# A change to a kernel

A Trainium2 kernel in Tile for eight cores. Each change is traced through the code before it is run; then its result is given, and at the end why.

## The inputs

From the reference program:

~~~python
kernel_name = 'mk_vit_tower_d1_tok_img1024_r4_f1b3a9'
~~~

The reference program's inputs, by name, type and shape, before any split over the cores:

~~~text
x: bfloat16 [32, 3, 96, 96]
L0_tok_W: bfloat16 [256, 768]
L0_tok_b: bfloat16 [256]
L0_tok_class_token: bfloat16 [1, 1, 256]
L0_tok_pos_embedding: bfloat16 [1, 37, 256]
L0_attn_ln1_w: bfloat16 [256]
L0_attn_ln1_b: bfloat16 [256]
L0_attn_q_w: bfloat16 [256, 256]
L0_attn_q_b: bfloat16 [256]
L0_attn_k_w: bfloat16 [256, 256]
L0_attn_k_b: bfloat16 [256]
L0_attn_v_w: bfloat16 [256, 256]
L0_attn_v_b: bfloat16 [256]
L0_attn_o_w: bfloat16 [256, 256]
L0_attn_o_b: bfloat16 [256]
L0_attn_ln2_w: bfloat16 [256]
L0_attn_ln2_b: bfloat16 [256]
L0_attn_fc_w: bfloat16 [1024, 256]
L0_attn_fc_b: bfloat16 [1024]
L0_attn_proj_w: bfloat16 [256, 1024]
L0_attn_proj_b: bfloat16 [256]
L0_ffn_gate_w: bfloat16 [16, 256]
L0_ffn_Wg: bfloat16 [16, 1024, 256]
L0_ffn_Wu: bfloat16 [16, 1024, 256]
L0_ffn_Wd: bfloat16 [16, 256, 1024]
L0_ffn_Sg: bfloat16 [512, 256]
L0_ffn_Su: bfloat16 [512, 256]
L0_ffn_Sd: bfloat16 [256, 512]
~~~

## The kernel

This version passes the check below.

~~~python
from concourse import mybir
import concourse.bass as bass
BF = mybir.dt.bfloat16
F32 = mybir.dt.float32
I32 = mybir.dt.int32
ALU = mybir.AluOpType
AF = mybir.ActivationFunctionType
ET = mybir.EngineType
AX = mybir.AxisListType.X
EPS = 1e-5
ALL = [list(range(8))]
LNEXP = "natural_log_exp_and_others"
GELU = "gelu_and_others"
def input_shard_spec():
    r = ("core_a", "core_b", "hbm")
    return {
        "x": (r, None, None, None),
        "L0_ffn_Wg": (r, None, None),
        "L0_ffn_Wu": (r, None, None),
        "L0_ffn_Wd": (r, None, None),
    }
def kernel(tc, ins, outs):
    nc = tc.nc
    with tc.sbuf_pool(name="sb", bufs=1) as sb, tc.psum_pool(name="ps", bufs=1) as ps:
        with tc.manual_schedule(engines={ET.PE, ET.Activation, ET.DVE}):
            body(tc, nc, sb, ps, ins, outs)
def body(tc, nc, sb, ps, ins, outs):
    V, A, G, T = nc.vector, nc.scalar, nc.gpsimd, nc.tensor
    def ap(n):
        h = ins[n]
        return h[tuple(slice(None) for _ in h.shape)]
    def t(shape, dt, name):
        return sb.tile(shape, dt, name=name)
    cnt = [0]
    cur = []
    def open_m(name, bufs):
        cm = tc.psum_pool(name=name, bufs=1)
        cur[:] = [cm, cm.__enter__(), bufs]
    def close_m():
        cur[0].__exit__(None, None, None)
    def pm(name):
        cnt[0] += 1
        return cur[1].tile([128, 512], F32, name=f"{name}{cnt[0]}", tag="m", bufs=cur[2])
    open_m("ma", 5)
    def ptw():
        cnt[0] += 1
        return ps.tile([128, 1024], BF, name=f"tw{cnt[0]}", tag="tw", bufs=1)
    def pw():
        cnt[0] += 1
        return ps.tile([128, 1024], BF, name=f"w{cnt[0]}", tag="w", bufs=2)
    def mm(out, lhsT, rhs, start, stop):
        return T.matmul(out, lhsT=lhsT, rhs=rhs, start=start, stop=stop, skip_group_check=True)
    def act(out, in_, func, **kw):
        return A.activation(out=out, in_=in_, func=func, **kw)
    A.preload_act_table_set(LNEXP)
    wz = t([128, 512], BF, "wz")
    V.memset(wz[:], 0.0)
    def warm(n, tag="tw", bufs=None):
        cnt[0] += 1
        d = ps.tile([128, 512], F32, name=f"warm{cnt[0]}", tag=tag, bufs=1 if tag == "tw" else 2)
        for _ in range(n):
            mm(d[:], wz[:, 0:128], wz[:], True, True)
    def keep(z, n):
        for _ in range(n):
            mm(z[:], wz[:, 0:128], wz[:], False, False)
    idt = t([128, 128], BF, "idt")
    G.memset(idt[:], 0.0)
    G.affine_select(out=idt[:], in_=idt[:], pattern=[[-1, 128]], compare_op=ALU.not_equal, fill=1.0, base=0, channel_multiplier=1)
    psel = t([96, 6, 2, 32], BF, "psel")
    G.memset(psel[:], 0.0)
    for half in range(2):
        v = psel[:, :, half, half:32:2]
        G.affine_select(out=v, in_=v, pattern=[[-16, 6], [-1, 16]], compare_op=ALU.not_equal, fill=1.0, base=0, channel_multiplier=1)
    Pm = t([39, 148], BF, "Pm")
    G.memset(Pm[:], 0.0)
    G.affine_select(out=Pm[:, 0:144], in_=Pm[:, 0:144], pattern=[[0, 4], [-1, 36]], compare_op=ALU.not_equal, fill=1.0, base=-1, channel_multiplier=1)
    G.affine_select(out=Pm[:, 0:144], in_=Pm[:, 0:144], pattern=[[0, 144]], compare_op=ALU.not_equal, fill=1.0, base=-37, channel_multiplier=1)
    G.affine_select(out=Pm[:, 144:148], in_=Pm[:, 144:148], pattern=[[0, 4]], compare_op=ALU.not_equal, fill=1.0, base=0, channel_multiplier=1)
    G.affine_select(out=Pm[:, 144:148], in_=Pm[:, 144:148], pattern=[[0, 4]], compare_op=ALU.not_equal, fill=1.0, base=-38, channel_multiplier=1)
    ones1 = t([1, 160], BF, "ones1")
    V.memset(ones1[:], 1.0)
    epst = t([128, 2], F32, "epst")
    V.memset(epst[:, 0:1], EPS)
    V.memset(epst[:, 1:2], EPS * EPS)
    def nat(name):
        return sb.tile([128, 4096], BF, name=name, tag=name[:3], bufs=1)
    xr = t([96, 12, 96], BF, "xr")
    nc.sync.dma_start(out=xr[:], in_=ap("x").rearrange("b c h w -> h (b c) w"))
    Wn = t([128, 2, 768], BF, "Wn")
    nc.sync.dma_start(out=Wn[:], in_=ap("L0_tok_W").rearrange("(h d) k -> d h k", h=2))
    ld = lambda out, in_: nc.sync.dma_start(out=out, in_=in_)
    posb = t([39, 256], BF, "posb")
    ld(posb[0:37, :], ap("L0_tok_pos_embedding")[0])
    ld(posb[37:38, :], ap("L0_tok_b").unsqueeze(0))
    ld(posb[38:39, :], ap("L0_tok_class_token")[0])
    qkvn = t([128, 3, 2, 256], BF, "qkvn")
    bqkv = t([1, 768], BF, "bqkv")
    for i, n in enumerate("qkv"):
        ld(qkvn[:, i], ap(f"L0_attn_{n}_w").rearrange("(h d) k -> d h k", h=2))
    for i, n in enumerate("qkv"):
        ld(bqkv[0:1, i * 256:i * 256 + 256], ap(f"L0_attn_{n}_b").unsqueeze(0))
    lnv = t([8, 128], BF, "lnv")
    for i, n in enumerate(["ln1_w", "ln1_b", "ln2_w", "ln2_b"]):
        ld(lnv[2 * i:2 * i + 2, :], ap("L0_attn_" + n).rearrange("(h d) -> h d", h=2))
    on = t([128, 2, 256], BF, "on")
    ld(on[:], ap("L0_attn_o_w").rearrange("(h d) k -> d h k", h=2))
    fcn = t([128, 8, 256], BF, "fcn")
    ld(fcn[:], ap("L0_attn_fc_w").rearrange("(c d) k -> d c k", d=128))
    pjn = t([128, 2, 1024], BF, "pjn")
    ld(pjn[:], ap("L0_attn_proj_w").rearrange("(h d) k -> d h k", h=2))
    ob = t([1, 256], BF, "ob")
    ld(ob[:], ap("L0_attn_o_b").unsqueeze(0))
    fcb = t([1, 1024], BF, "fcb")
    ld(fcb[:], ap("L0_attn_fc_b").unsqueeze(0))
    pjb = t([1, 256], BF, "pjb")
    ld(pjb[:], ap("L0_attn_proj_b").unsqueeze(0))
    gan = t([16, 256], BF, "gan")
    ld(gan[:], ap("L0_ffn_gate_w"))
    Wgt, Wut = nat("Wgn"), nat("Wun")
    Wgn = Wgt[:].rearrange("p (e c k) -> p e c k", e=2, c=8)
    Wun = Wut[:].rearrange("p (e c k) -> p e c k", e=2, c=8)
    Wdn = t([128, 2, 2, 1024], BF, "Wdn")
    Sgn = t([128, 4, 256], BF, "Sgn")
    Sun = t([128, 4, 256], BF, "Sun")
    Sdn = t([128, 2, 512], BF, "Sdn")
    for e in range(2):
        nc.sync.dma_start(out=Wgn[:, e], in_=ap("L0_ffn_Wg")[e].rearrange("(c d) k -> d c k", d=128))
        nc.sync.dma_start(out=Wun[:, e], in_=ap("L0_ffn_Wu")[e].rearrange("(c d) k -> d c k", d=128))
    nc.sync.dma_start(out=Sgn[:], in_=ap("L0_ffn_Sg").rearrange("(c d) k -> d c k", d=128))
    nc.sync.dma_start(out=Sun[:], in_=ap("L0_ffn_Su").rearrange("(c d) k -> d c k", d=128))
    nc.sync.dma_start(out=Sdn[:], in_=ap("L0_ffn_Sd").rearrange("(h d) k -> d h k", h=2))
    for e in range(2):
        nc.sync.dma_start(out=Wdn[:, e], in_=ap("L0_ffn_Wd")[e].rearrange("(h d) k -> d h k", h=2))
    units = []
    def evac(i, out, in_):
        if i % 2 == 0:
            V.tensor_copy(out=out, in_=in_)
        else:
            A.copy(out=out, in_=in_)
    def queue(dst, blocks):
        for k in range(0, len(blocks), 4):
            units.append((dst, k * 128, blocks[k:k + 4]))
    def pmb():
        cnt[0] += 1
        return cur[1].tile([128, 1024], BF, name=f"mw{cnt[0]}", tag="m", bufs=cur[2])
    def bg_pe(n=2, pool=pw):
        pt = pool()
        todo = [units.pop(0) for _ in range(n)]
        for j, src in enumerate(b for u in todo for b in u[2]):
            T.transpose(pt[:, j * 128:j * 128 + 128], src, idt[:])
        return pt, todo
    def bg_ev(eng, work):
        pt, todo = work
        assert all(u[0] is todo[0][0] for u in todo)
        k, n = todo[0][1], 512 * len(todo)
        evac(eng, todo[0][0][:, k:k + n], pt[:, 0:n])
    def bg(eng, n=2):
        bg_ev(eng, bg_pe(n))
    woT = t([128, 2, 256], BF, "woT")
    fcT = t([128, 8, 2, 128], BF, "fcT")
    pjT = t([128, 8, 256], BF, "pjT")
    WgT = t([128, 2, 8, 2, 128], BF, "WgT")
    WuT = t([128, 2, 8, 2, 128], BF, "WuT")
    WdT = t([128, 2, 8, 256], BF, "WdT")
    SgT = t([128, 4, 2, 128], BF, "SgT")
    SuT = t([128, 4, 2, 128], BF, "SuT")
    SdT = t([128, 4, 256], BF, "SdT")
    queue(fcT[:].rearrange("p c k n -> p (c k n)"), [fcn[:, c, kh * 128:kh * 128 + 128] for c in range(8) for kh in range(2)])
    queue(woT[:].rearrange("p k n -> p (k n)"), [on[:, dh, kh * 128:kh * 128 + 128] for kh in range(2) for dh in range(2)])
    queue(pjT[:].rearrange("p c d -> p (c d)"), [pjn[:, dh, c * 128:c * 128 + 128] for c in range(8) for dh in range(2)])
    for e in range(2):
        for dst, src in ((WgT, Wgn), (WuT, Wun)):
            queue(dst[:, e].rearrange("p c k n -> p (c k n)"), [src[:, e, c, kh * 128:kh * 128 + 128] for c in range(8) for kh in range(2)])
    queue(SgT[:].rearrange("p c k n -> p (c k n)"), [Sgn[:, c, kh * 128:kh * 128 + 128] for c in range(4) for kh in range(2)])
    queue(SuT[:].rearrange("p c k n -> p (c k n)"), [Sun[:, c, kh * 128:kh * 128 + 128] for c in range(4) for kh in range(2)])
    queue(SdT[:].rearrange("p c d -> p (c d)"), [Sdn[:, dh, c * 128:c * 128 + 128] for c in range(4) for dh in range(2)])
    for e in range(2):
        queue(WdT[:, e].rearrange("p c d -> p (c d)"), [Wdn[:, e, dh, c * 128:c * 128 + 128] for c in range(8) for dh in range(2)])
    warm(8)
    xs = t([96, 8, 148], BF, "xs")
    Wr = t([128, 2, 8, 96], BF, "Wr")
    xps = [pm("xp")[0:96, 0:192] for _ in range(5)] + [ps.tile([128, 512], F32, name="xp5", tag="w", bufs=2)[0:96, 0:192]]
    xsv = xs[:, :, 0:144].rearrange("p q (b gh g) -> p gh b g q", b=4, gh=6)
    for gh in range(6):
        for half in range(2):
            for c in range(3):
                mm(xps[gh][32 * c:32 * c + 32, :].rearrange("p (b g q) -> p b g q", b=4, g=6), psel[:, gh, half],
                   xr[:].rearrange("h (b c) (g hf q) -> h c hf b g q", c=3, hf=2, q=8)[:, c, half], half == 0, half == 1)
        evac(gh, xsv[:, gh], xps[gh].rearrange("p (b g q) -> p b g q", b=4, g=6))
    warm(2)
    V.tensor_copy(out=Wr[:, 0], in_=Wn[:, 0].rearrange("d (p q) -> d q p", q=8))
    A.copy(out=Wr[:, 1], in_=Wn[:, 1].rearrange("d (p q) -> d q p", q=8))
    WT = t([96, 8, 256], BF, "WT")
    wts = [pw(), pw()] + [cur[1].tile([128, 1024], BF, name=f"wt{i}", tag="m", bufs=5) for i in range(2)]
    for k in range(4):
        for j in range(4):
            q, h = k * 2 + j // 2, j % 2
            T.transpose(wts[k][0:96, j * 128:(j + 1) * 128], Wr[:, h, q], idt[:])
        evac(k, WT[:, k * 2:k * 2 + 2].rearrange("p q d -> p (q d)"), wts[k][0:96, 0:512])
    wt4 = cur[1].tile([128, 1024], BF, name="wt4", tag="m", bufs=5)
    h0p = [pm("h0")[0:74, 0:256] for _ in range(2)]
    for g in range(2):
        mm(h0p[g], Pm[:, g * 74:g * 74 + 74], posb[:], True, False)
        n = 74 if g == 0 else 70
        for q in range(8):
            mm(h0p[g][0:n], xs[:, q, g * 74:g * 74 + n], WT[:, q], False, q == 7)
    wqkv = t([128, 2, 768], BF, "wqkv")
    wtl = []
    for i in range(3):
        pt = pw() if i < 2 else wt4
        wtl.append(pt)
        for kh in range(2):
            for dh in range(2):
                T.transpose(pt[:, kh * 256 + dh * 128:kh * 256 + dh * 128 + 128], qkvn[:, i, dh, kh * 128:kh * 128 + 128], idt[:])
    zA, zB = pm("zA"), pm("zB")
    pt = ptw()
    T.transpose(pt[:, 0:8], lnv[:], idt[0:8, 0:8])
    mm(zA[:], ones1[:, 0:128], bqkv[:, 0:512], True, False)
    for j in range(4):
        mm(zB[32 * j:32 * j + 32, :], ones1[:, 128:160], bqkv[:, 256:768], True, False)
    def stats(src, name):
        st = t([74, 2, 6], F32, name + "st")
        mv = t([74, 2, 2], F32, name + "mv")
        return st, mv
    def stat(src, st, mv, g):
        V.bn_stats(out=st[:, g], in_=src[g] if isinstance(src, list) else src[:, g])
        V.bn_aggr(out=mv[:, g], in_=st[:, g])
    lt = t([74, 2], F32, "lt")
    def rstd(mv, r, g, scale=1.0, bias=0):
        act(lt[:, g:g + 1], mv[:, g, 1:2], AF.Ln, scale=scale, bias=epst[0:74, bias:bias + 1])
        return act(r[:, g:g + 1], lt[:, g:g + 1], AF.Exp, scale=-0.5)
    def add_ln(x, a, b, st, mv, r):
        for g in range(2):
            V.tensor_tensor(out=x[:, g], in0=a[:, g], in1=b[g], op=ALU.add)
        for g in range(2):
            V.bn_stats(out=st[:, g], in_=x[:, g])
        for g in range(2):
            V.bn_aggr(out=mv[:, g], in_=st[:, g])
        act(lt[:], mv[:, :, 1], AF.Ln, scale=1.0, bias=epst[0:74, 0:1])
        act(r[:], lt[:], AF.Exp, scale=-0.5)
    st1, mv1 = stats(h0p, "l1")
    r1, r1x = t([74, 2], F32, "r1"), t([74, 2], F32, "r1x")
    xn = t([74, 2, 256], BF, "xn")
    h0 = t([74, 2, 256], F32, "h0")
    x1 = t([74, 2, 256], F32, "x1")
    for g in range(2):
        stat(h0p, st1, mv1, g)
        rstd(mv1, r1, g, 1.0 + EPS, 1)
    lnT = t([128, 8], F32, "lnT")
    V.tensor_copy(out=lnT[:], in_=pt[:, 0:8])
    def wq(i, eng):
        evac(eng, wqkv[:, :, i * 256:i * 256 + 256], wtl[i][:, 0:512].rearrange("p (k d) -> p k d", k=2))
    for g in range(2):
        V.tensor_scalar(out=xn[:, g], in0=h0p[g], scalar1=mv1[:, g, 0:1], scalar2=r1[:, g:g + 1], op0=ALU.subtract, op1=ALU.mult)
    wq(2, 1)
    wq(0, 1)
    wq(1, 1)
    keep(zA, 2)
    def featmajor(src, dst, wi, vonly=False):
        pt = ptw()
        for g in range(2):
            for kh in range(2):
                T.transpose(pt[:, kh * 148 + g * 74:kh * 148 + g * 74 + 74], src[:, g, kh * 128:kh * 128 + 128], idt[0:74, 0:74])
        for kh in range(2):
            s = pt[:, kh * 148:kh * 148 + 148]
            d = dst[:, kh, 0:148]
            if wi is None:
                if kh == 0:
                    V.tensor_copy(out=dst[:, :, 0:148], in_=pt[:, 0:296].rearrange("p (k n) -> p k n", k=2))
            elif kh == 0 or vonly:
                V.tensor_scalar(out=d, in0=s, scalar1=lnT[:, wi + kh:wi + kh + 1], scalar2=lnT[:, wi + 2 + kh:wi + 3 + kh], op0=ALU.mult, op1=ALU.add)
            else:
                act(d, s, AF.Identity, scale=lnT[:, wi + 1:wi + 2], bias=lnT[:, wi + 3:wi + 4])
    xnT = t([128, 2, 160], BF, "xnT")
    G.memset(xnT[:, :, 148:160], 0.0)
    featmajor(xn, xnT, 0, True)
    zV = pm("zV")
    mm(zV[:, 0:256], ones1[:, 0:128], bqkv[:, 512:768], True, False)
    for j in range(4):
        mm(zV[32 * j:32 * j + 32, 256:320], ones1[:, 128:160], bqkv[:, 64 * j:64 * j + 64], False, False)
    bg(1)
    for kh in range(2):
        mm(zA[:], xnT[:, kh, 0:128], wqkv[:, kh, 0:512], False, kh == 1)
    for kh in range(2):
        for j in range(4):
            mm(zB[32 * j:32 * j + 32, :], xnT[:, kh, 128:160], wqkv[:, kh, 256:768], False, kh == 1)
    for kh in range(2):
        mm(zV[:, 0:256], xnT[:, kh, 0:128], wqkv[:, kh, 512:768], False, kh == 1)
    for kh in range(2):
        for j in range(4):
            mm(zV[32 * j:32 * j + 32, 256:320], xnT[:, kh, 128:160], wqkv[:, kh, 64 * j:64 * j + 64], False, kh == 1)
    def phi_exp(z, n, name):
        e = t([128, n], BF, name + "e")
        act(e[:], z, AF.Exp)
        return e
    def phi_min(e):
        V.tensor_scalar(out=e[:], in0=e[:], scalar1=1.0, scalar2=None, op0=ALU.min)
    def phi(z, e, n, name):
        r = t([128, n], BF, name)
        V.scalar_tensor_tensor(out=r[:], in0=z, scalar=1.0, in1=e[:], op0=ALU.add, op1=ALU.max)
        return r
    vA = t([128, 17, 16], BF, "vA")
    vB = t([128, 17, 16], BF, "vB")
    G.memset(vA[:, 16, :], 1.0)
    G.memset(vB[:, 16, :], 1.0)
    eA = phi_exp(zA[:], 512, "qkA")
    ekB = phi_exp(zB[:, 0:256], 256, "kB")
    eqB = phi_exp(zV[:, 256:320], 64, "qB")
    A.copy(out=vA[:, 0:16, :], in_=zV[:, 0:256].rearrange("p (h e) -> p e h", h=16))
    A.copy(out=vB[:, 0:16, :], in_=zB[:, 256:512].rearrange("p (h e) -> p e h", h=16))
    bg(1)
    for g in range(2):
        A.copy(out=h0[:, g], in_=h0p[g])
    w1 = bg_pe(1)
    w2 = bg_pe(2, ptw)
    phi_min(eA)
    phi_min(ekB)
    qkA = phi(zA[:], eA, 512, "qkA")
    phi_min(eqB)
    jobs = [(qkA[:, 64 * c:64 * c + 64], qkA[:, 256:512], vA, V) for c in range(4)]
    prs, p2s, Sbs = {}, {}, {}
    def prod1(n):
        q, k, v, E = jobs[n]
        pr = sb.tile([128, 4, 16, 16], BF, name=f"pr{n}", tag="pr", bufs=5)
        E.tensor_tensor(out=pr[:], in0=q.rearrange("p (h d) -> p h d", h=4).unsqueeze(2).to_broadcast([128, 4, 16, 16]),
                        in1=k.rearrange("p (h d) -> p h d", h=16).unsqueeze(1).to_broadcast([128, 4, 16, 16]), op=ALU.mult)
        prs[n] = pr
    def sum1(n, S):
        for d in range(16):
            mm(S, idt[:], prs[n][:].rearrange("p h g d -> p (h g) d")[:, :, d], d == 0, d == 15)
        Sb = t([128, 4, 16], BF, f"Sb{n}")
        A.copy(out=Sb[:].rearrange("p h g -> p (h g)"), in_=S)
        Sbs[n] = Sb
    def prod2(n):
        q, k, v, E = jobs[n]
        p2 = sb.tile([128, 4, 17, 16], BF, name=f"p2{n}", tag="p2", bufs=5)
        E.tensor_tensor(out=p2[:], in0=Sbs[n][:].unsqueeze(2).to_broadcast([128, 4, 17, 16]),
                        in1=v[:].unsqueeze(1).to_broadcast([128, 4, 17, 16]), op=ALU.mult)
        p2s[n] = p2
    atA = t([128, 256], BF, "atA")
    atB = t([128, 64], BF, "atB")
    NDs = []
    def sum2(n):
        ND = pm("ND")
        NDs.append(ND)
        for d in range(16):
            mm(ND[:, 0:68], idt[:], p2s[n][:].rearrange("p h e g -> p (h e) g")[:, :, d], d == 0, d == 15)
    def norm(n):
        ndv = NDs[n][:, 0:68].rearrange("p (h e) -> p h e", e=17)
        rc = t([128, 4], F32, f"rc{n}")
        V.reciprocal(out=rc[:], in_=ndv[:, :, 16])
        at = atA[:, 64 * n:64 * n + 64] if n < 4 else atB[:]
        V.tensor_tensor(out=at.rearrange("p (h e) -> p h e", e=16), in0=ndv[:, :, 0:16], in1=rc[:].unsqueeze(2).to_broadcast([128, 4, 16]), op=ALU.mult)
    prod1(0)
    kB = phi(zB[:, 0:256], ekB, 256, "kB")
    qB = phi(zV[:, 256:320], eqB, 64, "qB")
    jobs.append((qB[:], kB[:], vB, G))
    prod1(4)
    sum1(0, pm("S")[:, 0:64])
    bg_ev(1, w1)
    bg(1)
    prod1(1)
    prod1(2)
    sum1(1, pm("S")[:, 0:64])
    for g in range(2):
        rstd(mv1, r1x, g)
    prod2(0)
    prod1(3)
    sum1(2, pm("S")[:, 0:64])
    w3 = bg_pe()
    prod2(1)
    sum1(4, pm("S")[:, 0:64])
    prod2(4)
    bg_ev(1, w2)
    bg_ev(1, w3)
    for g in range(2):
        G.tensor_scalar(out=x1[:, g], in0=h0[:, g], scalar1=mv1[:, g, 0:1], scalar2=r1x[:, g:g + 1], op0=ALU.subtract, op1=ALU.mult)
    sum1(3, pm("S")[:, 0:64])
    prod2(2)
    prod2(3)
    sum2(0)
    bg(1)
    norm(0)
    sum2(1)
    norm(1)
    bg(1)
    sum2(2)
    norm(2)
    sum2(3)
    norm(3)
    sum2(4)
    norm(4)
    aT = t([128, 2, 148], BF, "aT")
    pt = ptw()
    for kh in range(2):
        T.transpose(pt[:, kh * 128:kh * 128 + 128], atA[:, kh * 128:kh * 128 + 128], idt[:])
    T.transpose(pt[0:64, 256:384], atB[:], idt[:])
    T.transpose(pt[64:128, 256:384], atB[:], idt[:])
    V.tensor_copy(out=aT[:, :, 0:128], in_=pt[:, 0:256].rearrange("p (k n) -> p k n", k=2))
    bv = pt[:, 256:384].rearrange("p (a b n) -> p a b n", a=2, b=2)
    V.tensor_copy(out=aT[0:64, :, 128:148], in_=bv[0:64, :, 0, 0:20])
    V.tensor_copy(out=aT[64:128, :, 128:148], in_=bv[64:128, :, 1, 0:20])
    op = [pm("op")[0:74, 0:256] for _ in range(2)]
    x2 = t([74, 2, 256], F32, "x2")
    st2, mv2 = stats(x2, "l2")
    r2 = t([74, 2], F32, "r2")
    xn2 = t([74, 2, 256], BF, "xn2")
    for g in range(2):
        mm(op[g], ones1[:, 0:74], ob[:], True, False)
        for _ in range(3):
            mm(op[g], wz[:, 0:74], wz[:, 0:256], False, False)
    for g in range(2):
        for kh in range(2):
            mm(op[g], aT[:, kh, g * 74:g * 74 + 74], woT[:, kh], False, kh == 1)
    z = [pm("z") for _ in range(3)]
    zg_ = ((0, 3), (3, 6), (6, 8))
    gaT = t([128, 2, 16], BF, "gaT")
    pt = ptw()
    for kh in range(2):
        T.transpose(pt[:, kh * 16:kh * 16 + 16], gan[:, kh * 128:kh * 128 + 128], idt[0:16, 0:16])
    for i, (c0, c1) in enumerate(zg_):
        for c in range(c0, c1):
            mm(z[i][:, (c - c0) * 148:(c - c0) * 148 + 148], fcb[:, c * 128:c * 128 + 128], ones1[:, 0:148], c == c0, False)
    works = [bg_pe(), bg_pe()]
    add_ln(x2, x1, op, st2, mv2, r2)
    V.tensor_copy(out=gaT[:].rearrange("p k e -> p (k e)"), in_=pt[:, 0:32])
    A.preload_act_table_set(GELU)
    bg_ev(1, works[0])
    for g in range(2):
        V.tensor_scalar(out=xn2[:, g], in0=x2[:, g], scalar1=mv2[:, g, 0:1], scalar2=r2[:, g:g + 1], op0=ALU.subtract, op1=ALU.mult)
    hx = t([74, 2, 256], F32, "hx")
    G.tensor_tensor(out=hx[:], in0=h0[:], in1=x2[:], op=ALU.add)
    warm(1)
    xn2T = t([128, 2, 148], BF, "xn2T")
    featmajor(xn2, xn2T, 4, True)
    bg_ev(0, works[1])
    gT = t([128, 8, 148], BF, "gT")
    sel = t([4, 128], BF, "sel")
    G.memset(sel[:], 0.0)
    for b in (0, -2):
        G.affine_select(out=sel[:], in_=sel[:], pattern=[[-1, 2], [0, 64]], compare_op=ALU.not_equal, fill=1.0, base=b, channel_multiplier=1)
    blk = t([128, 128], BF, "blk")
    G.memset(blk[:], 0.0)
    G.memset(blk[0:64, 0:64], 1.0)
    G.memset(blk[64:128, 64:128], 1.0)
    ji = t([128, 1], I32, "ji")
    G.iota(ji[0:64], pattern=[[0, 1]], base=0, channel_multiplier=1)
    G.iota(ji[64:128], pattern=[[0, 1]], base=0, channel_multiplier=1)
    jf = t([128, 1], F32, "jf")
    V.tensor_copy(out=jf[:], in_=ji[:])
    th0 = t([128, 1], F32, "th0")
    de = t([128, 1], F32, "de")
    ti = t([128, 1], I32, "ti")
    V.tensor_scalar(out=ti[:], in0=ji[:], scalar1=24, scalar2=1 << 23, op0=ALU.logical_shift_left, op1=ALU.bitwise_or)
    V.tensor_scalar(out=th0[:], in0=ti[:].bitcast(F32), scalar1=1.0, scalar2=None, op0=ALU.mult)
    nz = t([128, 1], F32, "nz")
    V.tensor_scalar(out=nz[:], in0=jf[:], scalar1=0.5, scalar2=None, op0=ALU.is_gt)
    V.tensor_tensor(out=th0[:], in0=th0[:], in1=nz[:], op=ALU.mult)
    n1 = t([128, 1], F32, "n1")
    V.tensor_scalar(out=n1[:], in0=jf[:], scalar1=1.5, scalar2=-0.25, op0=ALU.is_gt, op1=ALU.mult)
    V.tensor_scalar(out=n1[:], in0=n1[:], scalar1=1.0, scalar2=None, op0=ALU.add)
    V.tensor_tensor(out=de[:], in0=th0[:], in1=n1[:], op=ALU.mult)
    dB = t([128, 4, 128], BF, "dB")
    V.tensor_scalar(out=dB[:, 0], in0=blk[:], scalar1=de[:], scalar2=None, op0=ALU.mult)
    W2 = t([128, 4, 2], BF, "W2")
    for i in range(1, 4):
        V.tensor_scalar(out=dB[:, i], in0=blk[:], scalar1=3.0 / 64 ** i, scalar2=None, op0=ALU.mult)
    for i in range(4):
        V.tensor_copy(out=W2[:, i], in_=dB[:, i, 0:128:64])
    cj = t([128, 4], F32, "cj")
    base = 1.0
    cfin = 1.0 - sum(3.0 / 64 ** i for i in range(1, 4))
    for i in range(1, 4):
        V.tensor_scalar(out=cj[:, i:i + 1], in0=jf[:], scalar1=3.0 / 64 ** i, scalar2=1.0 - sum(3.0 / 64 ** q for q in range(1, i)), op0=ALU.mult, op1=ALU.add)
    id4 = idt[0:4, 0:4]
    onesb = t([128, 128], BF, "onesb")
    G.memset(onesb[:], 1.0)
    tri = t([128, 128], BF, "tri")
    G.memset(tri[:], 1.0)
    G.affine_select(out=tri[:], in_=tri[:], pattern=[[1, 128]], compare_op=ALU.is_ge, fill=0.0, base=0, channel_multiplier=-1)
    ioi = t([128, 148], I32, "ioi")
    G.iota(ioi[:], pattern=[[1, 148]], base=1, channel_multiplier=0)
    iob = t([128, 148], BF, "iob")
    G.tensor_copy(out=iob[:], in_=ioi[:])
    selc = t([18, 9, 2, 64], BF, "selc")
    G.memset(selc[:], 0.0)
    G.affine_select(out=selc[:].rearrange("p c e j -> p (c e) j"), in_=selc[:].rearrange("p c e j -> p (c e) j"), pattern=[[-1, 18], [0, 64]], compare_op=ALU.not_equal, fill=1.0, base=0, channel_multiplier=1)
    selq = t([4, 2, 64], BF, "selq")
    G.memset(selq[:], 0.0)
    for b in (0, -2):
        G.affine_select(out=selq[:, :, 21], in_=selq[:, :, 21], pattern=[[-1, 2]], compare_op=ALU.not_equal, fill=1.0, base=b, channel_multiplier=1)
    is1 = t([128, 1], F32, "is1")
    G.memset(is1[0:64], 0.0)
    G.memset(is1[64:128], 1.0)
    jp = t([128, 3], F32, "jp")
    for q in range(3):
        V.tensor_scalar(out=jp[:, q:q + 1], in0=jf[:], scalar1=float(64 * q + 1), scalar2=None, op0=ALU.add)
    for i, (c0, c1) in enumerate(zg_):
        for c in range(c0, c1):
            o = z[i][:, (c - c0) * 148:(c - c0) * 148 + 148]
            for kh in range(2):
                mm(o, fcT[:, c, kh], xn2T[:, kh], False, kh == 1)
        act(gT[:, c0:c1].rearrange("p c n -> p (c n)"), z[i][:, 0:(c1 - c0) * 148], AF.Gelu)
    A.preload_act_table_set(LNEXP)
    pp = [pm("pp")[0:74, 0:256] for _ in range(2)]
    for g in range(2):
        mm(pp[g], ones1[:, 0:74], pjb[:], True, False)
    for cs in ((0, 1, 2), (3, 4, 5), (6, 7)):
        for g in range(2):
            for c in cs:
                mm(pp[g], gT[:, c, g * 74:g * 74 + 74], pjT[:, c], False, c == 7)
    works = [bg_pe(), bg_pe(), bg_pe(2, pmb)]
    h1 = t([74, 2, 256], F32, "h1")
    h1b = t([74, 2, 256], BF, "h1b")
    st3, mv3 = stats(h1, "l3")
    r3 = t([74, 2], F32, "r3")
    hn = t([74, 2, 256], BF, "hn")
    warm(1)
    add_ln(h1, hx, pp, st3, mv3, r3)
    for w_ in works[:2]:
        bg_ev(1, w_)
    wk3 = works[2]
    G.tensor_copy(out=h1b[:], in_=h1[:])
    for g in range(2):
        V.tensor_scalar(out=hn[:, g], in0=h1[:, g], scalar1=mv3[:, g, 0:1], scalar2=r3[:, g:g + 1], op0=ALU.subtract, op1=ALU.mult)
    hna = t([128, 9, 256], BF, "hna")
    with tc.collective(replica_groups=ALL, shared_outs=[hna[:]], sems=1) as cc:
        (s,) = cc.sems
        k = cc.remote_dma_broadcast_einops(hna[0:74, 0:8, :], hn[:, 0, :], remote_sem=s, repeat="R p f -> S p R f")
        k = cc.remote_dma_broadcast_einops(hna[74:128, 0:8, :], hn[0:54, 1, :], remote_sem=s, repeat="R p f -> S p R f")
        k = cc.remote_dma_broadcast_einops(hna[:, 8, :], hn[54:70, 1, :], remote_sem=s, repeat="R p f -> S (R p) f")
        cc.wait_inc(s, 48, acquire=[hna[:]])
    hnT = t([128, 2, 148], BF, "hnT")
    featmajor(hn, hnT, None, True)
    work = bg_pe()
    lg = pm("lg")[0:74, 0:32].rearrange("p (g e) -> p g e", g=2)
    for g in range(2):
        for kh in range(2):
            mm(lg[:, g], hnT[:, kh, g * 74:g * 74 + 74], gaT[:, kh], kh == 0, kh == 1)
    nmx = t([74, 2], F32, "nmx")
    V.tensor_reduce(out=nmx[:], in_=lg, axis=AX, op=ALU.max, negate=True)
    bg_ev(0, work)
    warm(3)
    ex = t([74, 2, 16], F32, "ex")
    sm = t([74, 2], F32, "sm")
    for g in range(2):
        act(ex[:, g], lg[:, g], AF.Exp, bias=nmx[:, g:g + 1], accum_out=sm[:, g:g + 1])
    bg_ev(1, wk3)
    V.reciprocal(out=sm[:], in_=sm[:])
    wt = t([74, 2, 8, 2, 2], BF, "wt")
    hi = wt[:, :, :, 0, :]
    lo_ = wt[:, :, :, 1, :]
    exv = ex[:].rearrange("p g (s e) -> p g s e", e=2)
    V.tensor_tensor(out=hi, in0=exv, in1=sm[:].unsqueeze(2).unsqueeze(3).to_broadcast([74, 2, 8, 2]), op=ALU.mult)
    for g in range(2):
        V.scalar_tensor_tensor(out=lo_[:, g], in0=exv[:, g], scalar=sm[:, g:g + 1], in1=hi[:, g], op0=ALU.mult, op1=ALU.subtract)
    bg(1)
    pt = ptw()
    for g in range(2):
        T.transpose(pt[0:32, g * 74:g * 74 + 74], wt[:, g].rearrange("p s t e -> p (s t e)"), idt[0:74, 0:74])
    wT = t([32, 148], BF, "wT")
    V.tensor_copy(out=wT[:], in_=pt[0:32, 0:148])
    key = t([4, 8, 148], BF, "key")
    with tc.collective(replica_groups=ALL, shared_outs=[key[:]], sems=1) as cc:
        (s,) = cc.sems
        cc.remote_dma_broadcast_einops(key[:], wT[:], remote_sem=s, rearrange="R (S q) n -> S q R n")
        cc.wait_inc(s, 16, acquire=[key[:]])
    bg(1)
    warm(2)
    close_m()
    open_m("mb", 1)
    La, Lb = (cur[1].tile([128, 1024], F32, name=n) for n in ("La", "Lb"))
    for i, l in enumerate((La, Lb)):
        mm(l[:, 0:512], sel[:], key[:, 4 * i:4 * i + 4, 0:128], True, True)
        mm(l[:, 512:592], sel[:], key[:, 4 * i:4 * i + 4, 128:148], True, True)
    klo = t([4, 8, 16], BF, "klo")
    G.tensor_copy(out=klo[:], in_=key[:, :, 128:144])
    kt = pm("kt")
    kv = kt[:, 0:36].rearrange("p (c q) -> p c q", q=4)
    ktb = t([128, 9, 4], BF, "ktb")
    ktf = t([128, 9, 2], F32, "ktf")
    KP = 148.0 - 592 / 2.0
    junk1 = t([128, 592], BF, "junk1")
    junk2 = t([128, 592], BF, "junk2")
    msk = t([128, 4], BF, "msk")
    lo = t([128, 1], F32, "lo")
    lo2 = t([128, 2], F32, "lo2")
    sp, sp2 = kt[:, 128:144], kt[:, 64:66]
    tcur = th0
    for it in range(4):
        cd = t([128, 1], F32, f"cd{it}")
        ca = t([128, 1], F32, f"ca{it}")
        V.tensor_scalar(out=junk1[:], in0=La[:, 0:592], scalar1=tcur[:], scalar2=KP, op0=ALU.is_ge, op1=ALU.subtract, accum_out=cd[:])
        if it == 0:
            for c in range(9):
                lhs = key[:, c, 0:128] if c < 8 else klo[:].rearrange("p r i -> p (r i)")
                mm(kv[:, c], lhs, id4, True, True)
        work = bg_pe()
        warm(1)
        act(junk2[:], Lb[:, 0:592], AF.Sign, scale=-1.0, bias=tcur[:], accum_out=ca[:])
        if it == 0:
            A.copy(out=ktb[:], in_=kv)
            G.tensor_tensor(out=ktf[:], in0=ktb[:, :, 0:2], in1=ktb[:, :, 2:4], op=ALU.add)
        if it == 3:
            A.preload_act_table_set(GELU)
        bg_ev(1, work)
        V.scalar_tensor_tensor(out=msk[:, it:it + 1], in0=ca[:], scalar=-0.5, in1=cd[:], op0=ALU.mult, op1=ALU.is_ge)
        tn = t([128, 1], F32, f"tn{it}")
        if it == 0:
            mm(sp[:, 0:1], dB[:, 0], msk[:, 0:1], True, True)
            mm(sp2, msk[:, 0:1].to_broadcast([128, 128]), W2[:, 0], True, True)
            V.tensor_copy(out=lo[:], in_=sp[:, 0:1])
            V.tensor_tensor(out=tn[:], in0=cj[:, 1:2], in1=lo[:], op=ALU.mult)
            V.tensor_copy(out=lo2[:], in_=sp2)
        elif it < 3:
            for i in range(1, it + 1):
                mm(sp[:, it:it + 1], dB[:, i], msk[:, i:i + 1], i == 1, i == it)
            V.tensor_scalar(out=tn[:], in0=sp[:, it:it + 1], scalar1=cj[:, it + 1:it + 2], scalar2=lo[:], op0=ALU.add, op1=ALU.mult)
        tcur = tn
    for i in range(1, 4):
        mm(sp[:, 10:12], msk[:, i:i + 1].to_broadcast([128, 128]), W2[:, i], i == 1, i == 3)
    warm(2)
    thr = t([128, 2], F32, "thr")
    V.scalar_tensor_tensor(out=thr[:], in0=sp[:, 10:12], scalar=cfin, in1=lo2[:], op0=ALU.add, op1=ALU.mult)
    mk = t([128, 10, 2], BF, "mk")
    G.memset(mk[:, 9], 0.0)
    V.tensor_tensor(out=mk[:, 0:9], in0=ktf[:], in1=thr[:].unsqueeze(1).to_broadcast([128, 9, 2]), op=ALU.is_ge)
    close_m()
    open_m("mc", 5)
    pin = pm("pin")
    pv = pin[:, 0:20].rearrange("p (c e) -> p c e", e=2)
    mm(pin[:, 0:20], tri[:], mk[:].rearrange("p c e -> p (c e)"), True, False)
    for s_ in range(1, 10):
        mm(pv[:, s_:10], onesb[:], mk[:, 0:10 - s_], False, s_ == 9)
    warm(2)
    pos = t([128, 18], BF, "pos")
    V.tensor_tensor(out=pos[:], in0=pin[:, 0:18], in1=mk[:, 0:9].rearrange("p c e -> p (c e)"), op=ALU.mult)
    posd = t([128, 18, 2], BF, "posd")
    V.tensor_copy(out=posd[:], in_=pos[:].unsqueeze(2).to_broadcast([128, 18, 2]))
    ncl = t([128, 2], F32, "ncl")
    V.tensor_copy(out=ncl[:], in_=pin[:, 18:20])
    pt = ptw()
    T.transpose(pt[0:18, 0:128], pos[:], idt[:])
    posT = t([18, 128], BF, "posT")
    V.tensor_copy(out=posT[:], in_=pt[0:18, 0:128])
    oh = nat("Wgn_oh")[:, 0:2664].rearrange("p (c j) -> p c j", c=18)
    for c0, c1 in ((0, 4), (4, 8), (8, 13), (13, 18)):
        n = c1 - c0
        V.tensor_tensor(out=oh[:, c0:c1].rearrange("p c (a b) -> p c a b", b=2),
                        in0=iob[:].rearrange("p (a b) -> p a b", b=2).unsqueeze(1).to_broadcast([128, n, 74, 2]),
                        in1=posd[:, c0:c1].unsqueeze(2).to_broadcast([128, n, 74, 2]), op=ALU.is_equal)
    pra, prb, prc = pm("pra"), pm("prb"), pm("prc")
    posr = t([128, 1184], BF, "posr")
    for c in range(9):
        o = (pra, prb, prc)[c // 4][:, c % 4 * 128:c % 4 * 128 + 128]
        mm(o, selc[:, c].rearrange("p e j -> p (e j)"), posT[:], True, True)
    A.copy(out=posr[:, 0:512], in_=pra[:])
    A.copy(out=posr[:, 512:1024], in_=prb[:])
    A.copy(out=posr[:, 1024:1152], in_=prc[:, 0:128])
    nt = t([128, 1], F32, "nt")
    G.tensor_tensor(out=nt[:], in0=ncl[:, 1:2], in1=ncl[:, 0:1], op=ALU.subtract)
    G.tensor_tensor(out=nt[:], in0=nt[:], in1=is1[:], op=ALU.mult)
    G.tensor_tensor(out=nt[:], in0=nt[:], in1=ncl[:, 0:1], op=ALU.add)
    G.tensor_scalar(out=nt[:], in0=nt[:], scalar1=-1.0, scalar2=148.0, op0=ALU.mult, op1=ALU.add)
    V.tensor_scalar(out=posr[:, 1152:1184], in0=iob[:, 0:32], scalar1=nt[:], scalar2=150.0, op0=ALU.is_le, op1=ALU.mult)
    ohT = nat("Wun_ohT")[:, 0:3552].rearrange("p (q n) -> p q n", q=3)
    xg = t([128, 2, 2, 150], BF, "xg")
    G.memset(xg[:, :, :, 148], 0.0)
    for e in range(2):
        G.tensor_copy(out=xg[:, :, e, 149], in_=hnT[:, :, 144])
    ga = [pm("ga"), pm("ga")]
    for kh in range(2):
        for c in range(9):
            mm(ga[kh][:, 0:296], hna[:, c, kh * 128:kh * 128 + 128], oh[:, 2 * c:2 * c + 2].rearrange("p e j -> p (e j)"), c == 0, c == 8)
    V.tensor_copy(out=xg[:, 0, :, 0:148], in_=ga[0][:, 0:296].rearrange("p (e j) -> p e j", e=2))
    A.copy(out=xg[:, 1, :, 0:148], in_=ga[1][:, 0:296].rearrange("p (e j) -> p e j", e=2))
    for q in range(3):
        V.tensor_scalar(out=ohT[:, q], in0=posr[:], scalar1=jp[:, q:q + 1], scalar2=None, op0=ALU.is_equal)
    cnt[0] += 1
    wsp = ps.tile([128, 512], F32, name=f"wsp{cnt[0]}", tag="tw", bufs=1)
    def wsum(q, j0, m):
        for e in range(2):
            o = wsp[64 * e:64 * e + m, 2 * q:2 * q + 2]
            if q == 2:
                mm(wsp[64 * e:64 * e + 64, 4:5], selq[:, e], key[:, 0, 144:145], True, False)
                mm(wsp[64 * e:64 * e + 64, 5:6], onesb[0:1, 0:64], idt[0:1, 1:2], False, False)
            for c in range(9):
                mm(o, oh[:, 2 * c + e, j0:j0 + m], ktb[:, c, e:4:2], c == 0 and q < 2, c == 8)
    wsum(0, 0, 64)
    hT = t([128, 2, 8, 150], BF, "hT")
    for e in range(2):
        for c0, c1 in ((0, 3), (3, 6), (6, 8)):
            n = (c1 - c0) * 150
            zg, zu = pm("zg"), pm("zu")
            for z, w in ((zg, WgT), (zu, WuT)):
                for c in range(c0, c1):
                    for kh in range(2):
                        mm(z[:, (c - c0) * 150:(c - c0) * 150 + 150], w[:, e, c, kh], xg[:, kh, e], kh == 0, kh == 1)
            gl = sb.tile([128, 450], BF, name=f"gl{e}{c0}", tag="gl", bufs=3)
            act(gl[:, 0:n], zg[:, 0:n], AF.Gelu)
            V.tensor_tensor(out=hT[:, e, c0:c1].rearrange("p c n -> p (c n)"), in0=gl[:, 0:n], in1=zu[:, 0:n], op=ALU.mult)
    wsum(1, 64, 64)
    wsum(2, 128, 20)
    ws = t([128, 3, 2], F32, "ws")
    V.tensor_copy(out=ws[:].rearrange("p a b -> p (a b)"), in_=wsp[:, 0:6])
    wsel = t([128, 3], F32, "wsel")
    V.tensor_tensor(out=wsel[:], in0=ws[:, :, 0], in1=ws[:, :, 1], op=ALU.add)
    eo = t([128, 3, 256], BF, "eo")
    G.memset(eo[:, 2], 0.0)
    for q, (j0, m) in enumerate(((0, 64), (64, 64), (128, 22))):
        eop = pm("eop")
        for c in range(8):
            for e in range(2):
                mm(eop[64 * e:64 * e + m, 0:256], hT[:, e, c, j0:j0 + m], WdT[:, e, c], c == 0, c == 7)
        if q < 2:
            V.tensor_scalar(out=eo[:, q], in0=eop[:, 0:256], scalar1=wsel[:, q:q + 1], scalar2=None, op0=ALU.mult)
        else:
            V.tensor_scalar(out=eo[0:m, q], in0=eop[0:m, 0:256], scalar1=wsel[0:m, q:q + 1], scalar2=None, op0=ALU.mult)
            act(eo[64:64 + m, q], eop[64:64 + m, 0:256], AF.Copy, scale=wsel[64:64 + m, q:q + 1])
    hsT = t([128, 4, 148], BF, "hsT")
    sgu = []
    for c0, c1 in ((0, 2), (2, 4)):
        zg, zu = pm("sg"), pm("su")
        sgu.append((zg, zu))
        for z, w in ((zg, SgT), (zu, SuT)):
            for c in range(c0, c1):
                for kh in range(2):
                    mm(z[:, (c - c0) * 148:(c - c0) * 148 + 148], w[:, c, kh], hnT[:, kh], kh == 0, kh == 1)
        gs = sb.tile([128, 450], BF, name=f"gs{c0}", tag="gl", bufs=3)
        act(gs[:, 0:296], zg[:, 0:296], AF.Gelu)
        V.tensor_tensor(out=hsT[:, c0:c1].rearrange("p c n -> p (c n)"), in0=gs[:, 0:296], in1=zu[:, 0:296], op=ALU.mult)
    part = t([128, 10, 256], BF, "part")
    for c in range(0, 10, 2):
        sc = pm("sc")
        for b in range(2):
            n = 128 if c + b < 9 else 32
            for q in range(3) if c + b < 9 else (2,):
                mm(sc[0:n, b * 256:b * 256 + 256], ohT[:, q, (c + b) * 128:(c + b) * 128 + n], eo[:, q], q == 0 or c + b == 9, q == 2)
        if c < 8:
            evac(c // 2, part[:, c:c + 2].rearrange("p c d -> p (c d)"), sc[:])
        else:
            V.tensor_copy(out=part[:, 8], in_=sc[:, 0:256])
            A.copy(out=part[0:32, 9], in_=sc[0:32, 256:512])
    RA = t([128, 8, 256], BF, "RA")
    RB = t([128, 256], BF, "RB")
    RC = t([32, 256], BF, "RC")
    with tc.collective(replica_groups=ALL, shared_outs=[RA[:], RB[:], RC[:]], sems=2) as cc:
        s, s2 = cc.sems
        cc.remote_dma_broadcast_einops(RA[:], part[:, 0:8, :], remote_sem=s, rearrange="R p S f -> S p R f")
        cc.remote_dma_broadcast_einops(RB[:], part[:, 8, :], remote_sem=s2, rearrange="R (S p) f -> S (R p) f")
        cc.remote_dma_broadcast_einops(RC[:], part[0:32, 9, :], remote_sem=s2, rearrange="R (S p) f -> S (R p) f")
        cc.wait_inc(s, 16, acquire=[RA[:]])
        cc.wait_inc(s2, 32, acquire=[RB[:], RC[:]])
    assert not units, len(units)
    sBw = t([128, 8, 20], BF, "sBw")
    sCw = t([32, 8, 20], BF, "sCw")
    G.memset(sBw[:], 0.0)
    G.memset(sCw[:], 0.0)
    G.affine_select(out=sBw[:], in_=sBw[:], pattern=[[-16, 8], [-1, 20]], compare_op=ALU.not_equal, fill=1.0, base=0, channel_multiplier=1)
    G.affine_select(out=sCw[:], in_=sCw[:], pattern=[[-4, 8], [-1, 20]], compare_op=ALU.not_equal, fill=1.0, base=16, channel_multiplier=1)
    G.memset(sBw[:, :, 16:20], 0.0)
    G.memset(sCw[:, :, 0:16], 0.0)
    sB = t([128, 20], BF, "sB")
    sC = t([32, 20], BF, "sC")
    for dst, src in ((sB, sBw), (sC, sCw)):
        G.tensor_tensor(out=src[:, 0:4], in0=src[:, 0:4], in1=src[:, 4:8], op=ALU.add)
        G.tensor_tensor(out=src[:, 0:2], in0=src[:, 0:2], in1=src[:, 2:4], op=ALU.add)
        G.tensor_tensor(out=dst[:], in0=src[:, 0], in1=src[:, 1], op=ALU.add)
    shf = t([74, 128], BF, "shf")
    G.memset(shf[:], 0.0)
    G.affine_select(out=shf[:], in_=shf[:], pattern=[[-1, 128]], compare_op=ALU.not_equal, fill=1.0, base=74, channel_multiplier=1)
    fpA, fpB = pm("fpA"), pm("fpB")
    mm(fpA[:, 0:256], idt[0:74, :], h1b[:, 0], True, False)
    mm(fpA[:, 0:256], shf[:], h1b[:, 1], False, False)
    for c in range(4):
        mm(fpA[:, 0:256], hsT[:, c, 0:128], SdT[:, c], False, False)
    mm(fpB[0:20, 0:256], idt[0:74, 54:74], h1b[:, 1], True, False)
    for c in range(4):
        mm(fpB[0:20, 0:256], hsT[:, c, 128:148], SdT[:, c], False, False)
    FA = t([128, 256], BF, "FA")
    FB = t([20, 256], BF, "FB")
    for r in range(8):
        mm(fpA[:, 0:256], idt[:], RA[:, r], False, r == 7)
    V.tensor_copy(out=FA[:], in_=fpA[:, 0:256])
    mm(fpB[0:20, 0:256], sB[:], RB[:], False, False)
    mm(fpB[0:20, 0:256], sC[:], RC[:], False, True)
    A.copy(out=FB[:], in_=fpB[0:20, 0:256])
    OH = [t([128, 8, 256], BF, f"OA{h}") for h in range(2)]
    OB = t([20, 8, 256], BF, "OB")
    with tc.collective(replica_groups=ALL, shared_outs=[OH[0][:], OH[1][:], OB[:]], sems=3) as cc:
        s, s3, s2 = cc.sems
        for h in range(2):
            cc.remote_dma_broadcast_einops(OH[h][64 * h:64 * h + 64], FA[64 * h:64 * h + 64], remote_sem=(s, s3)[h], repeat="R p f -> S p R f")
        cc.remote_dma_broadcast_einops(OB[:], FB[:], remote_sem=s2, repeat="R p f -> S p R f")
        cc.wait_inc(s, 16, acquire=[OH[0][:]])
        cc.wait_inc(s3, 16, acquire=[OH[1][:]])
        cc.wait_inc(s2, 16, acquire=[OB[:]])
    o = outs[0][:, :, :].rearrange("(r b) n d -> b n r d", b=4)
    nc.sync.dma_start(out=o[0, 1:37], in_=OH[0][0:36])
    A.dma_start(out=o[1, 1:29], in_=OH[0][36:64])
    nc.sync.dma_start(out=o[1, 29:37], in_=OH[1][64:72])
    A.dma_start(out=o[2, 1:37], in_=OH[1][72:108])
    nc.sync.dma_start(out=o[3, 1:21], in_=OH[1][108:128])
    A.dma_start(out=o[3, 21:37], in_=OB[0:16])
    nc.sync.dma_start(out=o[:, 0], in_=OB[16:20])
    close_m()
~~~

## The check

Each version is built for the chip and then run in the instruction-level simulator with its race detector on. The run must end, and the outputs must be finite and agree with the reference within bounds. A version can fail by a data race, a semaphore race, a deadlock, NaN or inf, wrong values, a read of memory that it has not written, or a refusal by the build. The simulator fills memory that was never written with NaN and refuses most reads of bytes that still belong to an earlier tile. Tile gives a tile its slot at its first write; tiles of one tag take their slots in the order in which the code first writes them, while other ready work may be reordered; a deadlock over slots is found when the kernel is built. The race detector takes semaphore waits and drains, with what follows from them, as order. Queue order serves between TensorE's matmuls and transposes, except in the row-tile case below; on another engine it does not order a compute instruction's write after an earlier compute instruction's read, whatever the distance. It also counts as data races, when nothing orders them, two engines on one PSUM bank and 32-partition quadrant, reads included; two matmuls from different row tiles of one tiling mode into one bank and quadrant; and two Pool instructions in which different Q7 cores both read or both write the same 16 partitions, the cores being counted from each operand's start partition. A wait on an engine's compute instruction covers its earlier compute instructions. Most reads of SBUF or PSUM bytes last written under another tensor's name are refused, padding included.

## Change 1, to the kernel above

~~~diff
--- before.py
+++ after.py
@@ -358,24 +358,25 @@
     prod1(4)
     sum1(0, pm("S")[:, 0:64])
     bg_ev(1, w1)
-    bg(1)
+    w3 = bg_pe()
     prod1(1)
     prod1(2)
     sum1(1, pm("S")[:, 0:64])
-    for g in range(2):
-        rstd(mv1, r1x, g)
+    bg_ev(1, w3)
     prod2(0)
     prod1(3)
     sum1(2, pm("S")[:, 0:64])
+    rstd(mv1, r1x, 0)
     w3 = bg_pe()
     prod2(1)
     sum1(4, pm("S")[:, 0:64])
     prod2(4)
+    for g in range(2):
+        G.tensor_scalar(out=x1[:, g], in0=h0[:, g], scalar1=mv1[:, g, 0:1], scalar2=r1x[:, g:g + 1], op0=ALU.subtract, op1=ALU.mult)
+    sum1(3, pm("S")[:, 0:64])
+    rstd(mv1, r1x, 1)
     bg_ev(1, w2)
     bg_ev(1, w3)
-    for g in range(2):
-        G.tensor_scalar(out=x1[:, g], in0=h0[:, g], scalar1=mv1[:, g, 0:1], scalar2=r1x[:, g:g + 1], op0=ALU.subtract, op1=ALU.mult)
-    sum1(3, pm("S")[:, 0:64])
     prod2(2)
     prod2(3)
     sum2(0)
@@ -407,7 +408,7 @@
     xn2 = t([74, 2, 256], BF, "xn2")
     for g in range(2):
         mm(op[g], ones1[:, 0:74], ob[:], True, False)
-        for _ in range(3):
+        for _ in range(1):
             mm(op[g], wz[:, 0:74], wz[:, 0:256], False, False)
     for g in range(2):
         for kh in range(2):
@@ -430,7 +431,7 @@
         V.tensor_scalar(out=xn2[:, g], in0=x2[:, g], scalar1=mv2[:, g, 0:1], scalar2=r2[:, g:g + 1], op0=ALU.subtract, op1=ALU.mult)
     hx = t([74, 2, 256], F32, "hx")
     G.tensor_tensor(out=hx[:], in0=h0[:], in1=x2[:], op=ALU.add)
-    warm(1)
+    warm(2)
     xn2T = t([128, 2, 148], BF, "xn2T")
     featmajor(xn2, xn2T, 4, True)
     bg_ev(0, works[1])
~~~

### Trace

1. Hunks in diff order.
   - `bg(1)` becomes `w3 = bg_pe()`, and its evacuation `bg_ev(1, w3)` comes after `sum1(1, ...)`. It touches tag "w" and two units.
   - The loop `for g in range(2): rstd(mv1, r1x, g)` goes. `rstd(mv1, r1x, 0)` now follows `sum1(2, ...)`. It touches `lt` and `r1x`.
   - The two `G.tensor_scalar` that write `x1`, and `sum1(3, ...)`, move ahead of `bg_ev(1, w2)`. `rstd(mv1, r1x, 1)` is placed after `sum1(3, ...)`.
   - Zero matmuls into `op[g]` drop from three to one.
   - `warm(1)` becomes `warm(2)`, tag "tw".

2. First hunk: do units and slots still match? `fcT` queues 4 units, `woT` 1 and `pjT` 4. Earlier calls take fc 0-1 and fc 2-3, `w1` takes the wo unit, and `w2` takes pj 0-1. The new `w3` takes pj 2-3, just as `bg(1)` did. The second `w3` takes the first two `WgT` units, as before. Each pair has one destination, so the assert in `bg_ev` holds. The name `w3` is rebound only after `bg_ev(1, w3)` has consumed the first pair, so nothing is lost.

3. Tag "w" has two slots. `w1` is evacuated by `bg_ev(1, w1)` before the first `w3` is written, and the first `w3` is evacuated before the second `w3` is traced. `w2` sits in "tw", whose next user is the `ptw()` for `aT`, after `bg_ev(1, w2)`. For its slot, the second `w3` waits on PE at most for ACT evacuations that depend on earlier PE work. No cycle appears.

4. Still the first hunk: who writes `r1x` before its readers? The tile is `r1x = t([74, 2], F32, "r1x")`. Its only writer is `rstd`, through `act(r[:, g:g + 1], lt[:, g:g + 1], AF.Exp, scale=-0.5)`. With `g = 0` this fills column 0 only. The earlier call `rstd(mv1, r1, g, 1.0 + EPS, 1)` writes `r1`, a different tile.

5. The readers run by hand, in the new code order: `rstd(mv1, r1x, 0)`; second `w3`; `prod2(1)`; `sum1(4)`; `prod2(4)`; then the loop.
   - Trip g=0: `scalar2=r1x[:, 0:1]`, written by the Exp. Good.
   - Trip g=1 (last): `scalar2=r1x[:, 1:2]`. No earlier line writes column 1.
   - Only afterwards come `sum1(3, ...)` and `rstd(mv1, r1x, 1)`.

6. Could the dependency tracking turn this around, so that the Pool read takes the later value? Dependencies follow the traced accesses. A read traced before a write becomes a write-after-read edge, which holds the ACT write until the Pool read has finished. Thus the later Exp cannot supply the value on any permitted order. `manual_schedule` names PE, Activation and DVE; Pool being left free does not remove the edge.

7. What lies in those bytes? The pool has `bufs=1`, and the default tag follows the name "r1x", shared with no other tile. No memset covers it. On the printed lines the four bytes per partition over 74 partitions were never written, so the simulator holds NaN there. `x1[:, 1]` would take it, and `add_ln(x2, x1, op, ...)` would carry it to `x2`, `hx` and `h1`, hence towards the outputs. The origin is the read of column 1 before its first write.

8. Moved `sum1(3, ...)`: it needs `prs[3]` from `prod1(3)`, traced earlier. `prod2(3)` reads `Sb3` after its ACT copy, also earlier. The S tile takes an "m" slot whose previous holders end with traced reads, such as `A.copy(out=h0[:, g], in_=h0p[g])` and the earlier S copies. Nothing here depends on the two evacuations now behind it on ACT.

9. `lt` column 0 and column 1 are each written by Ln and read by Exp in order; the split calls leave that intact. The `x1` operands are SBUF, so Pool may read them.

10. Second and third hunks: the `op[g]` group still opens with `start=True` from `ob`. `wz` is zero by `V.memset(wz[:], 0.0)`, so two fewer zero additions change no value, and the true products follow with `False`. `warm(2)` writes the same `d` twice with `True, True` on one engine. Its "tw" slot follows the `gaT` copy from the previous `pt` and precedes `featmajor`. Both places close.

11. Weighing: one fault, certain on every schedule. The g=1 `G.tensor_scalar` reads `r1x[:, 1:2]` before any write. NaN would be its consequence, met after the read itself. The forecast is a failure as a read of memory never written, with NaN as the alternative label.

Verdict before the run: it reads memory that it has not written, or goes out of bounds (chance of passing: 2 in 100).

### Result

The version read memory that it had not written, or went out of bounds.

~~~text
concourse.bass_interp.WorkerFailure: Worker process crashed during simulation: 1 (exit code 1), 2 (exit code 1), 3 (exit code 1), 4 (exit code 1), 5 (exit code 1), 6 (exit code 1), 7 (exit code 1), 8 (exit code 1)
Worker 1 raised RuntimeError: Attempt to read data for sbuf tensor r1x_337 (id: 48) accessed memory that's uninitialized
(The other workers' errors are in this exception's `raised`, and on stderr.)
~~~

## Trying a fix

Step 5 found this fault, with step 7 on the unwritten bytes. The message's sbuf tensor r1x_337 (id 48) is the tile `r1x`, read in column 1 by the moved loop; workers 1 to 8 all crash because every core runs that loop, and Worker 1's error is printed.

~~~diff
--- before.py
+++ after.py
@@ -372,8 +372,8 @@
     sum1(4, pm("S")[:, 0:64])
     prod2(4)
-    for g in range(2):
-        G.tensor_scalar(out=x1[:, g], in0=h0[:, g], scalar1=mv1[:, g, 0:1], scalar2=r1x[:, g:g + 1], op0=ALU.subtract, op1=ALU.mult)
     sum1(3, pm("S")[:, 0:64])
     rstd(mv1, r1x, 1)
+    for g in range(2):
+        G.tensor_scalar(out=x1[:, g], in0=h0[:, g], scalar1=mv1[:, g, 0:1], scalar2=r1x[:, g:g + 1], op0=ALU.subtract, op1=ALU.mult)
     bg_ev(1, w2)
     bg_ev(1, w3)
~~~

Both columns of `r1x` now have an Exp before the Pool loop, so each trip reads written bytes. The split `rstd` calls and the delayed evacuations stay, and the loop still precedes those evacuations. No tile or slot count changes, and the order on ACT, PE and DVE is the one the change gave. A fault hidden in the moved evacuations or in `warm(2)` is the remaining risk; the tags w, tw and m show none. Chance of passing: 95 in 100.

The patched version passed the check.

The run confirms that with both `rstd` calls ahead of the Pool loop the version passes; it was not run on a chip. The patch cures the fault and adds no other order. It gives up one part of the change, the place of the `x1` lines ahead of `sum1(3, ...)`; they still stand ahead of the two evacuations. The other hunks passed only together, so none is proven alone.

## Why change 1 failed

The deciding rule comes from the check's text: a version can fail by a read of memory that it has not written. Before the change, `for g in range(2): rstd(mv1, r1x, g)` wrote both columns ahead of the Pool loop.

On a chip (not run) the failing code would scale `x1[:, 1]`, and all that follows from it, by whatever those bytes held, so the result could not be relied on.

The trace in hindsight. The forecast was right. Step 5 decided it, by running the loop by hand. Step 6 closed the escape that the later Exp might come first, and step 7 ruled out a memset or another tile's write.

The result settles that the read is refused at `r1x` itself, before NaN could spread as step 7 described. The patched version keeps the new `w3` placement, `sum1(3, ...)` ahead of the two evacuations, the single zero matmul and `warm(2)`, which agrees with steps 2, 3, 8 and 10 for this check.

To carry over. When a loop that fills a tile column by column is split and its calls are moved apart, run every trip of each reader's loop and find the write of that very column ahead of it in code order.
